# A change to a kernel

A Trainium2 kernel in raw Bass. Each change is traced through the code before it is run; then its result is given, and at the end why.

## The inputs

The reference program's inputs, by name, type and shape:

~~~text
x: float32 [32, 32, 256]
ctx_1024: float32 [32, 257, 256]
mask_BxSxS_ik0: int32 [32, 32, 32]
mask_BxS2_if0: int32 [32, 257]
L0_xattn_Wq1: float32 [256, 512]
L0_xattn_Wk1: float32 [256, 512]
L0_xattn_Wv1: float32 [256, 512]
L0_xattn_Wk2: float32 [256, 512]
L0_xattn_Wv2: float32 [256, 512]
L0_xattn_Wo: float32 [512, 256]
L0_xattn_bo: float32 [256]
L0_attn_Wq: float32 [256, 256]
L0_attn_bq: float32 [256]
L0_attn_Wk: float32 [256, 256]
L0_attn_bk: float32 [256]
L0_attn_Wv: float32 [256, 256]
L0_attn_bv: float32 [256]
L0_attn_Wg: float32 [256, 256]
L0_attn_bg: float32 [256]
L0_attn_gamma: float32 [16]
L0_ffn_gate_w: float32 [8, 256]
L0_ffn_gate_b: float32 [8]
L0_ffn_w1: float32 [8, 256, 1024]
L0_ffn_b1: float32 [8, 1024]
L0_ffn_w2: float32 [8, 1024, 256]
L0_ffn_b2: float32 [8, 256]
L0_ffn_sw1: float32 [256, 1024]
L0_ffn_sb1: float32 [1024]
L0_ffn_sw2: float32 [1024, 256]
L0_ffn_sb2: float32 [256]
L1_xattn_sa_w: float32 [6, 4, 256, 256]
L1_xattn_sa_b: float32 [6, 4, 256]
L1_xattn_ca_w: float32 [6, 4, 256, 256]
L1_xattn_ca_b: float32 [6, 4, 256]
L1_xattn_ln_g: float32 [6, 3, 256]
L1_xattn_ln_b: float32 [6, 3, 256]
L1_xattn_w1: float32 [6, 256, 1024]
L1_xattn_b1: float32 [6, 1024]
L1_xattn_w2: float32 [6, 1024, 256]
L1_xattn_b2: float32 [6, 256]
L1_attn_Wqkv: float32 [256, 768]
L1_attn_Wo: float32 [256, 256]
L1_attn_bo: float32 [256]
L1_ffn_g1: float32 [256]
L1_ffn_be1: float32 [256]
L1_ffn_mix_w: float32 [256, 256]
L1_ffn_mix_b: float32 [256]
L1_ffn_g2: float32 [256]
L1_ffn_be2: float32 [256]
L1_ffn_router_w: float32 [256, 8]
L1_ffn_w1: float32 [8, 256, 1024]
L1_ffn_b1: float32 [8, 1024]
L1_ffn_w2: float32 [8, 1024, 256]
L1_ffn_b2: float32 [8, 256]
L2_xattn_Wk: float32 [256, 256]
L2_xattn_bk: float32 [256]
L2_xattn_Wv: float32 [256, 256]
L2_xattn_bv: float32 [256]
L2_xattn_Wq: float32 [256, 256]
L2_xattn_bq: float32 [256]
L2_xattn_Woff: float32 [80, 256]
L2_xattn_boff: float32 [80]
L2_xattn_Wo: float32 [256, 256]
L2_xattn_bo: float32 [256]
L2_attn_proj_mat: float32 [16, 128]
L2_attn_Wq: float32 [256, 256]
L2_attn_bq: float32 [256]
L2_attn_Wk: float32 [256, 256]
L2_attn_bk: float32 [256]
L2_attn_Wv: float32 [256, 256]
L2_attn_bv: float32 [256]
L2_attn_Wo: float32 [256, 256]
L2_attn_bo: float32 [256]
L2_ffn_w_gate: int32 [768, 256]
L2_ffn_w_up: int32 [768, 256]
L2_ffn_w_down: int32 [256, 768]
L3_xattn_Wq: float32 [256, 256]
L3_xattn_bq: float32 [256]
L3_xattn_Wkv: float32 [512, 256]
L3_xattn_bkv: float32 [512]
L3_xattn_q_gamma: float32 [16]
L3_xattn_q_beta: float32 [16]
L3_xattn_k_gamma: float32 [16]
L3_xattn_k_beta: float32 [16]
L3_xattn_Wproj: float32 [256, 256]
L3_xattn_bproj: float32 [256]
L3_attn_a_logit: float32 [256]
L3_attn_W_dx: float32 [272, 256]
L3_attn_b_dx: float32 [256]
L3_attn_W_x: float32 [272, 256]
L3_attn_b_x: float32 [256]
L3_attn_W_gx: float32 [256, 256]
L3_attn_b_gx: float32 [256]
L3_attn_W_ga: float32 [256, 256]
L3_attn_b_ga: float32 [256]
L3_attn_W_o: float32 [256, 256]
L3_attn_b_o: float32 [256]
L3_ffn_Wq: float32 [256, 256]
L3_ffn_bq: float32 [256]
L3_ffn_Wk: float32 [256, 256]
L3_ffn_bk: float32 [256]
L3_ffn_Wv: float32 [256, 256]
L3_ffn_bv: float32 [256]
L3_ffn_Wp: float32 [256, 256]
L3_ffn_bp: float32 [256]
L3_ffn_Wr: float32 [15, 256]
L3_ffn_br: float32 [15]
L3_ffn_Ws: float32 [2, 256]
L3_ffn_bs: float32 [2]
L3_ffn_temperature: float32 [16, 1, 1]
L3_ffn_query_embedding: float32 [16, 1, 16]
~~~

## The kernel

This version passes the check below. Parts that the changes do not touch are left out, as marked.

~~~python
from contextlib import ExitStack
import numpy as np
import concourse.bass as bass
from concourse import mybir
F32 = mybir.dt.float32
I32 = mybir.dt.int32
ALU = mybir.AluOpType
ACT = mybir.ActivationFunctionType
AX = mybir.AxisListType
P = 128
NB = 32
LQ = 32
# ... lines 13 to 1610 left out
def fourier_attention(E, w, rows, bq, bk, proj):
    nc, ps = E.nc, E.ps
    wq, wk, wv, wo = w
    NCHK = 4
    ROUND = 2
    CH = ROUND * NCHK
    MAGIC = 12582912.0
    TURN = 6.283185
    with ExitStack() as st:
# ... lines 1620 to 1629 left out
        with nc.Fori(0, NG // ROUND) as pair:
            g0 = pair * ROUND
            with nc.Block(no_gpsimd_drain=True) as block:
                @block.tensor
                def _(pe):
# ... lines 1635 to 1653 left out
                    def project(hc):
                        if hc >= 2:
                            pe.wait_ge(s["turns_ready"], hc - 1)
                        for i in range(2):
                            for a in range(4):
                                h = 4 * (hc % NCHK) + a
                                last = mm(ps[:, 2 * (hc % 2) + i, a * P:(a + 1) * P], proj[:, h % 8], qk[:, hc // NCHK, 2 * i + h // 8], start=True, stop=True)
# ... lines 1661 to 1670 left out
                    def values(hc):
                        pe.wait_ge(s["masked"], hc + 1)
                        gi = hc // NCHK
                        if hc == 0:
                            pe.wait_ge(s["v_ready"], ROUND)
                        if hc == NCHK:
                            pe.wait_ge(s["o_ready"], 1)
                        for a in range(4):
                            h = 4 * (hc % NCHK) + a
# ... lines 1680 to 1689 left out
                        pe.wait_ge(s["oT_ready"], gi + 1)
                        for c in range(DC):
                            last = mm(ps[:, 7, D:2 * D], oT[:, c], wo[:, c], start=c == 0, stop=c == DC - 1)
                        last.then_inc(s["y_ready"], 1)
                    project(0)
                    project(1)
                    for k in range(CH + 1):
                        if k < CH:
                            scores(k)
                        if k:
                            values(k - 1)
                        if k + 2 < CH:
                            project(k + 2)
                        if k == NCHK + 2:
                            transpose_o(0)
                        if k == NCHK + 3:
                            output(0)
                    transpose_o(1)
                    output(1)
                @block.vector
                def _(dve):
                    v = nc.vector
                    link = chain(dve, s["dve_step"])
                    xg = [E.x[:, bass.ds(g0 + gi, 1)].rearrange("p a d -> p (a d)") for gi in range(ROUND)]
                    for gi in range(ROUND):
                        layer_norm(dve, link, v, s, gi, n_sb[:, gi], xg[gi], stats[:, gi]).then_inc(s["n_ready"], 1)
                    for gi in range(ROUND):
                        dve.wait_ge(s["v_psum"], gi + 1)
                        v.tensor_tensor(v_sb[:, gi], ps[:, 7, 0:D], rows["bv"], ALU.add).then_inc(s["v_ready"], 1)
                    def reduce_angles(hc):
                        u, f = turns[:, hc % 2], frac[:, hc % 2]
                        dve.wait_ge(s["turns_ready"], hc + 1)
                        link(v.tensor_scalar(rnd[:], u, MAGIC, -MAGIC, ALU.add, ALU.add))
                        if hc >= 2:
                            dve.wait_ge(s["cos_ready"], hc - 1)
                        v.tensor_tensor(f, u, rnd[:], ALU.subtract).then_inc(s["frac_ready"], 1)
                        dve.wait_ge(s["frac_ready"], hc + 1)
                        v.scalar_tensor_tensor(u, f, -1.0, f, ALU.mult, ALU.max).then_inc(s["abs_ready"], 1)
                    def mask(hc):
                        dve.wait_ge(s["scores_done"], hc + 1)
                        if hc >= 2:
                            dve.wait_ge(s["o_done"], hc - 1)
                        v.scalar_tensor_tensor(sc[:, hc % 2], ps[:, 4 + hc % 2].rearrange("p (a q) -> p a q", a=4), 1.0 / 128,
                                               E.c("same_seq").unsqueeze(1).to_broadcast([P, 4, P]), ALU.mult, ALU.mult).then_inc(s["masked"], 1)
                    def output(gi):
                        dve.wait_ge(s["y_ready"], gi + 1)
                        link(v.tensor_tensor(ytmp[:], ps[:, 7, D:2 * D], rows["bo"], ALU.add))
                        v.tensor_tensor(xg[gi], xg[gi], ytmp[:], ALU.add).then_inc(s["x_done"], 1)
                        dve.wait_ge(s["x_done"], gi + 1)
                    reduce_angles(0)
                    for k in range(CH):
                        if k + 1 < CH:
                            reduce_angles(k + 1)
                        mask(k)
                    output(0)
                    output(1)
                @block.gpsimd
                def _(pool):
                    for gi in range(ROUND):
                        power(E, pool, s, gi, stats[:, gi, 8:9], stats[:, gi, 7:8], 1e-5)
                @block.scalar
                def _(act):
                    a = nc.scalar.activation
                    for gi in range(ROUND):
                        act.wait_ge(s["nT_psum"], gi + 1)
                        nc.scalar.copy(nT[:].rearrange("p c t -> p (c t)"), ps[:, 7, 0:D]).then_inc(s["nT_ready"], 1)
                        act.wait_ge(s["qk_psum"], gi + 1)
                        for i in range(4):
                            b = (bq, bk)[i // 2]
                            last = a(qk[:, gi, i], ps[:, 6, i * P:(i + 1) * P], ACT.Identity, bias=b[:, i % 2:i % 2 + 1])
                        last.then_inc(s["qk_ready"], 1)
                    def to_turns(hc):
                        act.wait_ge(s["p_done"], hc + 1)
                        if hc >= 2:
                            act.wait_ge(s["cos_ready"], hc - 1)
                        nc.scalar.mul(turns[:, hc % 2], ps[:, 2 * (hc % 2):2 * (hc % 2) + 2].rearrange("p a b -> p (a b)"), float(0.25 / (2 * np.pi))).then_inc(s["turns_ready"], 1)
                    def take_o(gi):
                        act.wait_ge(s["o_done"], (gi + 1) * NCHK)
                        nc.scalar.copy(o_sb[:], ps[:, 6, gi * D:(gi + 1) * D]).then_inc(s["o_ready"], 1)
                    def take_oT(gi):
# ... lines 1770 to 1784 stand in the diff
                            take_oT(0)
                    take_o(1)
                    take_oT(1)
            end_round(nc, handles)
def gated_mlp(E, w_ints, up, down):
    nc = E.nc
    HC = HID // P
    with ExitStack() as st:
        s, handles = signals(st, nc, "glu", MLP_SIGNALS)
        t, pre = signals(st, nc, "deq", "scaled")
        nT = st.enter_context(nc.sbuf_tensor("glu_nT", [P, DC, NG * P], F32))
        hid = st.enter_context(nc.sbuf_tensor("glu_hid", [P, 2, HC, NG * P // 2], F32))
        sil = st.enter_context(nc.sbuf_tensor("glu_sil", [P, 2, NG * P // 2], F32))
        with nc.Block(no_gpsimd_drain=True) as block:
            @block.vector
            def _(dve):
                for i, (dst, src) in enumerate(w_ints):
                    nc.vector.tensor_scalar(dst, src, float(np.float32(1.0 / 127.0)), None, ALU.mult).then_inc(t["scaled"], 1)
                dve.wait_ge(t["scaled"], len(w_ints))
        end_round(nc, pre)
        feature_major(E, "glut", nT)
        steps = [{"up": up, "down": down, "half": half, "into": E.x, "weight": lambda g: 1.0} for half in range(2)]
        mlp_block(E, s, (hid, sil), nT, steps, HC, None, glu=True)
        end_round(nc, handles)
def gated_recurrence(E, w, rows):
    nc, ps = E.nc, E.ps
    w_dx, w_x, w_gx, w_ga, w_o, pe_dx, pe_x = w
    HALF = NG * P // 2
    col = E.col
    with ExitStack() as st:
        def sb(name, shape):
            return st.enter_context(nc.sbuf_tensor(f"rec_{name}", [P] + shape, F32))
        nT = sb("nT", [DC, NG * P])
        feature_major(E, "rect", nT)
        s, handles = signals(st, nc, "rec", "expit rest_ready root_ready xh_psum xh_ready gates_psum gates_ready scan_done y_ready x_done dve_step var_ready added_eps power_ready")
        expit, keep = sb("expit", [DC]), sb("keep", [DC])
        xh, gx, ga = sb("xh", [DC, HALF]), sb("gx", [DC, HALF]), sb("ga", [DC, HALF])
        co, hh, ytmp = sb("co", [DC, HALF]), sb("hh", [2, DC, HALF]), sb("ytmp", [2, D])
        with nc.Block(no_gpsimd_drain=True) as block:
            @block.tensor
            def _(pe):
                mm = nc.tensor.matmul
                for half in range(2):
                    if half:
                        pe.wait_ge(s["xh_ready"], half)
                    for m in range(DC):
                        for c in range(DC):
                            mm(ps[:, m], w_x[:, c, m * P:(m + 1) * P], nT[:, c, half * HALF:(half + 1) * HALF], start=c == 0, stop=False)
                        last = mm(ps[:, m], pe_x[:, m * P:(m + 1) * P], E.c("pe")[0:16].unsqueeze(1).to_broadcast([16, HALF // P, P]), start=False, stop=True)
                    last.then_inc(s["xh_psum"], 1)
                    pe.wait_ge(s["xh_ready"], half + 1)
                    if half:
                        pe.wait_ge(s["gates_ready"], half)
                    for i, wg in enumerate((w_gx, w_ga)):
                        for m in range(DC):
                            for c in range(DC):
                                last = mm(ps[:, 2 + 2 * i + m], wg[:, c, m * P:(m + 1) * P], xh[:, c], start=c == 0, stop=c == DC - 1)
                    last.then_inc(s["gates_psum"], 1)
                for half in range(2):
                    pe.wait_ge(s["scan_done"], half + 1)
                    for t in range(HALF // P):
                        n = half * (HALF // P) + t
                        if n >= 2:
                            pe.wait_ge(s["x_done"], n - 1)
                        g = n
                        o = ps[:, 6 + n % 2, 0:D]
                        for c in range(DC):
                            mm(o, nT[:, c, g * P:(g + 1) * P], w_dx[:, c], start=c == 0, stop=False)
                        mm(o, E.c("pe")[0:16], pe_dx, start=False, stop=False)
                        for c in range(DC):
                            last = mm(o, hh[:, half, c, t * P:(t + 1) * P], w_o[:, c], start=False, stop=c == DC - 1)
                        last.then_inc(s["y_ready"], 1)
            @block.gpsimd
            def _(pool):
                power(E, pool, s, 0, keep[:], keep[:], 0.0, "half")
            @block.scalar
            def _(act):
                a = nc.scalar.activation
                a(expit[:], col("L3_attn_a_logit"), ACT.Sigmoid).then_inc(s["expit"], 1)
                for half in range(2):
                    act.wait_ge(s["gates_psum"], half + 1)
                    if half:
# ... lines 1867 to 1953 left out
        def cut(w, at, names, out=D):
# ... lines 1955 to 2119 left out
~~~

## The check

Each version is built for the chip and then run in the instruction-level simulator with its race detector on. The run must end, and the outputs must be finite and agree with the reference within bounds. A version can fail by a data race, a semaphore race, a deadlock, NaN or inf, wrong values, a read of memory that it has not written, or a refusal by the build. The simulator fills memory that was never written with NaN and refuses most reads of bytes that still belong to an earlier tile.

## Change 1, to the kernel above

~~~diff
--- before.py
+++ after.py
@@ -1770,15 +1770,16 @@
                         act.wait_ge(s["oT_psum"], gi + 1)
                         nc.scalar.copy(oT[:].rearrange("p c t -> p (c t)"), ps[:, 7, 0:D]).then_inc(s["oT_ready"], 1)
                     to_turns(0)
+                    to_turns(1)
                     for k in range(CH):
-                        if k + 1 < CH:
-                            to_turns(k + 1)
                         act.wait_ge(s["frac_ready"], k + 1)
                         if k >= 2:
                             act.wait_ge(s["scores_done"], k - 1)
                         a(sin[:, k % 2], frac[:, k % 2], ACT.Sin, scale=TURN).then_inc(s["sin_ready"], 1)
                         act.wait_ge(s["abs_ready"], k + 1)
                         a(cos[:, k % 2], turns[:, k % 2], ACT.Sin, scale=-TURN, bias=half_pi[:]).then_inc(s["cos_ready"], 1)
+                        if k + 2 < CH:
+                            to_turns(k + 2)
                         if k == NCHK + 1:
                             take_o(0)
                         if k == NCHK + 2:
~~~

### Trace

1. The diff has two places, both on the ACT queue of `fourier_attention`.
   - Added before the loop: `to_turns(1)`. It reads PSUM banks 2 and 3, writes `turns[:, 1]`, waits on `p_done` and increments `turns_ready`.
   - In the loop, `if k + 1 < CH: to_turns(k + 1)` leaves the head, and `if k + 2 < CH: to_turns(k + 2)` comes after `cos(k)` and ahead of `if k == NCHK + 1: take_o(0)`. It touches `turns` slot k % 2, banks 2*(k % 2) and the next, `p_done`, `cos_ready` and `turns_ready`. The constants are CH = 8, NCHK = 4.

2. Coverage of the calls. Before: 0, then 1 to 7 at k = 0 to 6. After: 0 and 1, then 2 to 7 at k = 0 to 5. Each hc is issued once and in ascending order, so `turns_ready` still reaches 8 and means the same prefix.

3. Is the early `to_turns(1)` safe? It waits `p_done >= 2`. PE issues `project(0)` and `project(1)` before its loop, with no `turns_ready` wait for hc < 2. Slot 1 and banks 2-3 differ from those of hc = 0. In the old order it was already ahead of `sin(0)`, so the stream is the same up to that point.

4. Can `to_turns(k + 2)` overwrite `turns[:, k % 2]` while it is still read? DVE reads slot k % 2 for `rnd`, for `f`, and in place for the absolute value, whose completion gives `abs_ready`. ACT waits `abs_ready >= k + 1`, then `cos(k)` reads the slot and increments `cos_ready`. `to_turns(k + 2)` waits `cos_ready >= (k + 2) - 1 = k + 1`. For k = 0 that is 1, for k = 3 it is 4, for k = 5 it is 6: each is met by the cos just issued, on its completion. The slot is free by then.

5. Are the PSUM banks guarded? `project(hc)` for hc >= 2 waits `turns_ready >= hc - 1`, the copy of hc - 2 out of the same bank pair. `to_turns(hc)` waits `p_done >= hc + 1`. Both waits are unchanged; the line that increments `p_done` is left out, and the target hc + 1 fits one increment per `project`.

6. Progress in early trips. PE at k runs `scores(k)`, `values(k - 1)`, `project(k + 2)`. At k = 0: `scores(0)` then `project(2)`, which needs `turns_ready >= 1`; ACT after `cos(0)` waits `p_done >= 3` and gets it. At k = 1: `values(0)` needs `masked >= 1`. DVE runs `reduce_angles(1)`, which needs `turns_ready >= 2`, already given by `to_turns(1)`, then `mask(0)`. Then `project(3)` lets `to_turns(3)` go. At k = 3, `values(2)` needs `masked >= 3`, hence `reduce_angles(3)` and `turns_ready >= 4`, supplied at ACT k = 1. No cycle here.

7. Does `take_o(0)` behind `to_turns(7)` matter? ACT at k = 5 issues `sin(5)`, `cos(5)`, then `to_turns(7)` since 7 < 8, and only after that `take_o(0)` since 5 == NCHK + 1. `to_turns(7)` begins with `act.wait_ge(s["p_done"], 8)`, which needs `project(7)`.
   - PE issues `project(7)` at k = 5, behind `scores(5)` and `values(4)`.
   - `values(4)` has hc == NCHK, so it executes `pe.wait_ge(s["o_ready"], 1)`.
   - The printed increment of `o_ready` is in `take_o`, whose first call stands behind ACT's wait for `p_done >= 8`.
   Thus PE waits for `o_ready`, held behind ACT's wait for `p_done`, held behind PE's wait. Each engine follows its own instruction stream, so neither can step past its wait.

8. Did the old order avoid this? At ACT k = 5 it ran `to_turns(6)`, `sin(5)`, `cos(5)`, `take_o(0)`, and `to_turns(7)` came at k = 6. `to_turns(6)` needs `project(6)`, issued at PE k = 4 after `values(3)`, which has no `o_ready` wait. So `take_o(0)` was reachable before `project(7)` was required, and the cycle comes with the new position.

9. Could another engine break it? DVE at k = 5 finishes `reduce_angles(6)`, since `to_turns(6)` ran at ACT k = 4, and can do `mask(5)`. At k = 6 it enters `reduce_angles(7)` and waits `turns_ready >= 8`. It never touches `o_ready` or `p_done` in the printed lines.

10. Weighing: steps 3 to 6 show no unordered access on the way. The cycle of step 7 is independent of timing and is met in the first trip of `pair`. The forecast is a hang, with PE at `o_ready` and ACT at `p_done`.

Verdict before the run: it deadlocks (chance of passing: 2 in 100).

### Result

The version deadlocked.

~~~text
DeadlockException: Deadlock detected!
simulate(): machine quiescent with 41 timeline(s) still parked — deadlock:
  core 0 I-12107: parked on SemWait { wait: SyncWait { sync_type: semaphore, id: 107, ant_name: Some("four_o_ready"), wait_mode: sem_ge_imm, wait_value: Some(1), wait_reg: None }, receive_overhead_ns: 29 }
  core 0 I-12266: parked on SemWait { wait: SyncWait { sync_type: semaphore, id: 237, ant_name: Some("four_turns_ready"), wait_mode: sem_ge_imm, wait_value: Some(8), wait_reg: None }, receive_overhead_ns: 7 }
  core 0 I-12362: parked on SemWait { wait: SyncWait { sync_type: semaphore, id: 238, ant_name: Some("four_p_done"), wait_mode: sem_ge_imm, wait_value: Some(8), wait_reg: None }, receive_overhead_ns: 4 }
[cut]
~~~

## Why change 1 failed

Another version passed the same check. Against the failing version:

~~~diff
--- before.py
+++ after.py
@@ -1778,10 +1778,10 @@
                         a(sin[:, k % 2], frac[:, k % 2], ACT.Sin, scale=TURN).then_inc(s["sin_ready"], 1)
                         act.wait_ge(s["abs_ready"], k + 1)
                         a(cos[:, k % 2], turns[:, k % 2], ACT.Sin, scale=-TURN, bias=half_pi[:]).then_inc(s["cos_ready"], 1)
+                        if k == NCHK:
+                            take_o(0)
                         if k + 2 < CH:
                             to_turns(k + 2)
-                        if k == NCHK + 1:
-                            take_o(0)
                         if k == NCHK + 2:
                             take_oT(0)
                     take_o(1)
~~~

The deciding rule comes from the code: each engine works through its own stream in order, so a wait holds up everything behind it. At `k == 5` ACT issues `sin`, `cos`, then `to_turns(7)`, whose `act.wait_ge(s["p_done"], hc + 1)` asks for 8. `take_o(0)`, the first printed increment of `o_ready`, stands behind it. On PE at `k == 5`, `values(4)` has `hc == NCHK` and waits `o_ready >= 1`; `project(7)`, the eighth projection, stands behind that.

The message prints both ends: `four_o_ready` at 1 and `four_p_done` at 8. The third, `four_turns_ready` at 8, is DVE in `reduce_angles(7)`, starved by the same hold.

In the passing kernel `to_turns(7)` was issued at `k == 6`, after `take_o(0)` at `k == 5`, which protected it.

The repair issues `take_o(0)` at `k == NCHK`, ahead of `to_turns(6)` and `to_turns(7)`. Its wait is `o_done >= 4`, likely met by `values(3)`, which PE issues at `k == 4` before `project(6)`; the `o_done` increment is in left-out lines. This cures the cycle. A chip would hang too: the Trainium skill's architecture overview gives each engine its own instruction stream, joined to the others only through semaphores, and its page on debugging hangs names unsatisfiable waits as a cause. That was not run.

The trace in hindsight. The forecast was right. Step 7 decided it, and step 8 correctly told why the old order escaped. One detail of step 4 is false: the absolute value is not taken in place, since `scalar_tensor_tensor(u, f, -1.0, f, ...)` reads only `f` and overwrites the `turns` slot `u`. Its completion still gives `abs_ready`, so the step's conclusion stands. Recounted: 4 + 1 = 5 for `take_o(0)`, 5 + 2 = 7 for the projection, 7 + 1 = 8 for `p_done`; all agree with the message. Step 9's prediction that DVE stops at `turns_ready >= 8` is confirmed as well. Step 5 assumed one `p_done` increment per `project` from left-out lines; the parked value 8 fits that. The passing repair keeps the `to_turns` positions, and its pass bears out step 4's conclusion about reuse of the `turns` slots, for the simulator only.

To carry over. When a software pipeline is deepened by issuing a stage one trip earlier, list the one-off calls that this stage now overtakes on its queue, and check whether the producer it waits for stands behind a wait that one of those calls must satisfy.
